# A change to a kernel

A Trainium2 kernel in raw Bass for eight cores. Each change is traced through the code before it is run; then its result is given, and at the end why.

## The inputs

From the reference program:

~~~python
kernel_name = 'mk_hybrid_d2_jaxref_r8_1127d9'
~~~

The reference program's inputs, by name, type and shape, before any split over the cores:

~~~text
L0_attn_a_resid_pre: float32 [8, 256, 256]
L0_attn_a_Wq: float32 [2048, 256]
L0_attn_a_Wk: float32 [2048, 256]
L0_attn_a_Wv: float32 [2048, 256]
L0_attn_a_Wo: float32 [256, 2048]
L0_attn_b_attn_norm_w: float32 [256]
L0_attn_b_Wq: float32 [256, 256]
L0_attn_b_Wk: float32 [256, 256]
L0_attn_b_Wv: float32 [256, 256]
L0_attn_b_Wg: float32 [256, 256]
L0_attn_b_Wo: float32 [256, 256]
L0_attn_b_conv_wq: float32 [256, 4]
L0_attn_b_conv_wk: float32 [256, 4]
L0_attn_b_conv_wv: float32 [256, 4]
L0_attn_b_gnorm_w: float32 [32]
L0_attn_b_mlp_norm_w: float32 [256]
L0_attn_b_W_gate: float32 [256, 704]
L0_attn_b_W_down: float32 [352, 256]
L0_ffn_router_w: float32 [16, 256]
L0_ffn_w_gate: float32 [16, 256, 176]
L0_ffn_w_up: float32 [16, 256, 176]
L0_ffn_w_down: float32 [16, 176, 256]
L0_ffn_sh_gate: float32 [256, 704]
L0_ffn_sh_up: float32 [256, 704]
L0_ffn_sh_down: float32 [704, 256]
L0_ffn_sh_gate_w: float32 [256, 1]
L1_attn_a_Wq: float32 [2048, 256]
L1_attn_a_Wk: float32 [2048, 256]
L1_attn_a_Wv: float32 [2048, 256]
L1_attn_a_Wg: float32 [2048, 256]
L1_attn_a_Wo: float32 [256, 2048]
L1_attn_a_Ws1: float32 [16, 256]
L1_attn_a_Ws2: float32 [1024, 16]
L1_attn_a_bs2: float32 [1024]
L1_attn_a_g_norm_weight: float32 [128]
L1_attn_b_norm_w: float32 [256]
L1_attn_b_select_proj_w: float32 [256, 256]
L1_attn_b_select_proj_b: float32 [256]
L1_attn_b_select_gate: float32 [256]
L1_attn_b_x_proj_w: float32 [384, 256]
L1_attn_b_dt_proj_w: float32 [256, 128]
L1_attn_b_dt_proj_b: float32 [256]
L1_attn_b_A_log: float32 [256, 128]
L1_attn_b_D_param: float32 [256]
L1_attn_b_out_proj_w: float32 [256, 256]
L1_ffn_gate_w: float32 [8, 256]
L1_ffn_w1: float32 [8, 176, 256]
L1_ffn_w2: float32 [8, 256, 176]
L1_ffn_w3: float32 [8, 176, 256]
L1_ffn_sw1: float32 [352, 256]
L1_ffn_sw2: float32 [256, 352]
L1_ffn_sw3: float32 [352, 256]
~~~

## The kernel

This version passes the check below. Parts that the changes do not touch are left out, as marked.

~~~python
from contextlib import ExitStack
import numpy as np
import concourse.bass as bass
from concourse import mybir
F32 = mybir.dt.float32
BF16 = mybir.dt.bfloat16
F32R = mybir.dt.float32r
ALU = mybir.AluOpType
ACT = mybir.ActivationFunctionType
AX = mybir.AxisListType.X
P = 128
CORES = 8
S, D = 256, 256
KC = D // P
CT = S // P
LN_EPS = 1e-5
CAUSAL = S + P
class Chain:
    def __init__(self, eng, sem):
        self.eng, self.sem, self.k = eng, sem, 0
    def mark(self, ins):
        ins.then_inc(self.sem, 1)
        self.k += 1
    def wait(self, carrier=None):
        self.eng.wait_ge(self.sem, self.k)
        if carrier is not None:
            self.eng.memset(carrier, 0.0)
    def link(self, ins, carrier=None):
        self.mark(ins)
        self.wait(carrier)
# ... lines 31 to 65 left out
class Shared:
    def __init__(self, nc, ctx, dram):
# ... lines 68 to 70 left out
        self.xn = sb("xn", [P, CT, D])
        self.xT = sb("xT", [P, KC, S])
        self.bn = sb("bn", [P, CT, 6])
        self.moments = sb("moments", [P, CT, 2])
        self.var_eps, self.rstd = sb("var_eps", [P, CT]), sb("rstd", [P, CT])
        self.minus_half = sb("minus_half", [P, 64])
        self.ident = sb("ident", [P, P])
# ... lines 78 to 85 left out
        return self.sems[-1]
    def end_block(self):
# ... lines 88 to 96 stand in the diff
    chain.wait()
# ... lines 98 to 108 stand in the diff
def pe_three(nc, bank, highs, lows, start, stop, **kw):
    nc.tensor.matmul(bank, highs[0], highs[1], start=start, stop=False, **kw)
    nc.tensor.matmul(bank, highs[0], lows[1], start=False, stop=False, **kw)
    return nc.tensor.matmul(bank, lows[0], highs[1], start=False, stop=stop, **kw)
def pool_low(nc, value, high, low):
    return nc.gpsimd.tensor_tensor(low, value, high.bitcast(F32), ALU.subtract)
def pe_features(nc, src, ident, banks, done):
    for kc in range(KC):
        for j in range(CT):
            last = nc.tensor.transpose(banks[kc][:, j * P:(j + 1) * P], src[:, j, kc * P:(kc + 1) * P], ident[:, :])
        last.then_inc(done, 1)
def pe_stay_busy(nc, sh, bank, source, products):
    for _ in range(products):
        nc.tensor.matmul(bank, sh.ident[:, :], source[:, :, :], start=True, stop=True, skip_group_check=True)
def load_block(nc, sh, following):
    x_in, cleared, ident_ready = sh.sem("x_in"), sh.sem("ld_cleared"), sh.sem("ld_ident")
    own, var_ready, rstd_ready = sh.sem("ld_own"), sh.sem("ld_var"), sh.sem("ld_rstd")
    with nc.Block() as block:
# ... lines 127 to 131 left out
        def _(pool):
            nc.gpsimd.memset(sh.minus_half[:, :], -0.5).then_inc(cleared, 1)
            nc.gpsimd.memset(sh.ident[:, :], 0.0).then_inc(cleared, 1)
            nc.gpsimd.memset(sh.identb[:, :], 0.0).then_inc(cleared, 1)
            pool.wait_ge(cleared, 3)
            for m in (sh.ident, sh.identb):
                nc.gpsimd.affine_select(out=m[:, :], in_=m[:, :], compare_op=ALU.not_equal, fill=1.0, base=0,
                                        pattern=[[-1, P]], channel_multiplier=1).then_inc(ident_ready, 1)
            pool_rstd(nc, sh, pool, var_ready, rstd_ready)
# ... lines 141 to 147 stand in the diff
        def _(sp):
            sp.dma_start(sh.dram["out"].rearrange("(j p) d -> p j d", p=P), sh.x[:, :, :]).then_inc(sh.out_done, 16)
# ... lines 150 to 156 left out
def l0_attention_block(nc, sh, loads, following):
    d = sh.dram
    H, DH = A0_HEADS, 128
# ... lines 160 to 163 left out
    SPLIT = 6
# ... lines 165 to 168 left out
    qk_high, qk_low, vo_high, vo_low = s("qk_high"), s("qk_low"), s("vo_high"), s("vo_low")
    qk_done, v_done, q_ready, k_ready, v_ready = s("qk_done"), s("v_done"), s("q_ready"), s("k_ready"), s("v_ready")
# ... lines 171 to 177 stand in the diff
        w = loads.w.rearrange("p r (a m) -> p r a m", a=4)
        w_h, w_l = (sb(f"w_{n}", [P, SPLIT, 4, D], F32R) for n in "hl")
# ... lines 180 to 188 left out
        zb = ps("z_bank", [P, 2, S])
# ... lines 190 to 200 left out
        def _(pe):
# ... lines 202 to 211 left out
            def project_v(pair, j):
                h = 2 * pair
                both = lambda w_, kc: w_[:, h % SPLIT:h % SPLIT + 2, 2, kc * P:(kc + 1) * P]
# ... lines 215 to 223 left out
            def scores(h):
# ... lines 225 to 228 left out
                for half, (c0, c1) in enumerate(QCOLS):
                    last = nc.tensor.matmul(score[h % 2][:, c0:c1], q[:, h % 2, half * P:(half + 1) * P],
                                            k[:, h % 2, 0:(half + 1) * P], start=True, stop=True, skip_group_check=True)
                last.then_inc(scores_done, 1)
            def turn(h):
                pe.wait_ge(probs_ready, h + 1)
                for blk in range(CAUSAL // P):
                    last = nc.tensor.transpose(score[h % 2][:, blk * P:(blk + 1) * P],
                                               probs[:, h % 2, blk * P:(blk + 1) * P], sh.ident[:, :])
                last.then_inc(turned, 1)
            def values(h):
# ... lines 240 to 243 left out
                nc.tensor.matmul(zb[:, 0, :], v[:, h // 2 % 2, 0, h % 2, :], probsT[:, h % 2, 0:S], start=True, stop=False,
                                 skip_group_check=True)
                nc.tensor.matmul(zb[:, 0, P:S], v[:, h // 2 % 2, 1, h % 2, :], probsT[:, h % 2, S:CAUSAL], start=False, stop=True,
                                 skip_group_check=True).then_inc(z_done, 1)
            def output(h):
                pe.wait_ge(z_ready, h + 1)
                pe.wait_ge(vo_low, h + 1)
                for j in range(CT):
# ... lines 252 to 261 stand in the diff
            scores(0)
# ... lines 263 to 265 left out
            for h in range(H):
                if h + 1 < H:
                    scores(h + 1)
                else:
                    pe.wait_ge(v_ready, H // 2 - 1)
                    pe_stay_busy(nc, sh, vb[H // 2 % 2][:, :, :], sh.xT, 3)
# ... lines 272 to 279 left out
            pe_stay_busy(nc, sh, vb[H // 2 % 2][:, :, :], sh.xT, 1)
            output(H - 1)
            pe_stay_busy(nc, sh, zb[:, :, :], sh.xT, 4)
        @block.scalar
        def _(act):
            def high_qk(h):
# ... lines 286 to 288 left out
                nc.scalar.activation(w_h[:, h % SPLIT, 0:2, :], w[:, h % RING, 0:2, :], ACT.Copy).then_inc(qk_high, 1)
            def high_vo(h):
                if h >= SPLIT:
                    act.wait_ge(wo_done, h - SPLIT + 1)
                nc.scalar.activation(w_h[:, h % SPLIT, 2:4, :], w[:, h % RING, 2:4, :], ACT.Copy).then_inc(vo_high, 1)
            def take_qk(h):
# ... lines 295 to 297 left out
                nc.scalar.activation(q[:, h % 2, :], qkb[h % 2][:, 0, :], ACT.Copy, scale=SCALE).then_inc(q_ready, 1)
                nc.scalar.activation(k[:, h % 2, :], qkb[h % 2][:, 1, :], ACT.Copy).then_inc(k_ready, 1)
            def take_v(pair):
# ... lines 301 to 303 left out
                nc.scalar.activation(v[:, pair % 2, :, :, :], vb[pair % 2][:, :, :].rearrange("p j (a e) -> p j a e", a=2),
                                     ACT.Copy).then_inc(v_ready, 1)
# ... lines 306 to 315 left out
            for kc in range(KC):
                act.wait_ge(xT_banked, kc + 1)
                nc.scalar.activation(x_h[:, kc, :], qkb[kc][:, 0, :], ACT.Copy).then_inc(xT_ready, 1)
                nc.scalar.activation(sh.xT[:, kc, :], qkb[kc][:, 0, :], ACT.Copy).then_inc(xT_ready, 1)
# ... lines 320 to 330 left out
            for h in range(H):
# ... lines 332 to 336 left out
                if h + 1 < H:
# ... lines 338 to 343 stand in the diff
                pool.wait_ge(qk_high, h + 1)
# ... lines 345 to 362 left out
            pool_rstd(nc, sh, pool, var_ready, rstd_ready)
        @block.vector
        def _(dve):
            chain = Chain(dve, own)
# ... lines 367 to 393 left out
            def take_z(h):
                dve.wait_ge(z_done, h + 1)
                if h >= 2:
                    dve.wait_ge(wo_done, h - 1)
                nc.vector.tensor_copy(z_h[:, h % 2, :], zb[:, 0, :]).then_inc(z_high, 1)
                dve.wait_ge(z_high, h + 1)
                nc.vector.tensor_tensor(z_l[:, h % 2, :], zb[:, 0, :], z_h[:, h % 2, :].bitcast(F32),
# ... lines 401 to 410 left out
            for h in range(H):
# ... lines 412 to 420 left out
                if h + 1 < H:
# ... lines 422 to 428 stand in the diff
    loads.router, loads.router_in = loads.constant(router, [P, KC, experts + 1])
# ... lines 430 to 432 left out
def ffn_block(nc, sh, loads, following, tag, weights, experts, top, n_tiles, gated):
    E, T = experts, n_tiles
    R = E + 1
    AHEAD = 4
    BANKS, RING = 5, FFN_RING
# ... lines 438 to 446 left out
    gu_high, gu_low, down_high, down_low = s("gu_high"), s("gu_low"), s("down_high"), s("down_low")
# ... lines 448 to 453 stand in the diff
        GU = 2 * KC * P
# ... lines 455 to 462 left out
        probs, rest = sb("probs", [P, CT, E + pad]), sb("rest", [P, CT, E + pad])
# ... lines 464 to 468 left out
        bcast = [ps(f"bcast{i}", [P, 2 * S]) for i in range(2)]
# ... lines 470 to 476 left out
        def _(sp):
            for t in range(RING, T):
# ... lines 479 to 483 left out
        def _(pe):
# ... lines 485 to 495 left out
            def broadcast(t):
                if t >= 2:
                    pe.wait_ge(hidden_done, t - 1)
                nc.tensor.matmul(bcast[t % 2][:, 0:S], onehot[:, t * P:(t + 1) * P], shares[:, :],
                                 start=True, stop=True).then_inc(bcast_done, 1)
            def project(t):
                pe.wait_ge(down_low, t + 1)
                pe.wait_ge(hidden_low, t + 1)
                for j in range(CT):
# ... lines 505 to 514 stand in the diff
                for kc in range(KC):
                    last = nc.tensor.matmul(logits[:, j, :], sh.xT[:, kc, j * P:(j + 1) * P], rt[:, kc, :],
                                            start=kc == 0, stop=kc == KC - 1, skip_group_check=True)
# ... lines 518 to 531 left out
            for t in range(T):
                if t and t + AHEAD < T:
                    gate_up(t + AHEAD)
                if t + 3 < T:
                    broadcast(t + 3)
                project(t)
            pe_stay_busy(nc, sh, bcast[T % 2][:, :], sh.xT, 3 if following.first else 0)
        @block.scalar
        def _(act):
            def high_gate_up(t):
# ... lines 542 to 544 left out
                nc.scalar.activation(gu_h[:, t % BANKS, :], w[:, t % RING, 0:GU], ACT.Copy).then_inc(gu_high, 1)
# ... lines 546 to 550 left out
            def high_hidden(t):
                act.wait_ge(hidden_done, t + 1)
                if t >= HIDDEN:
                    act.wait_ge(down_done, t - HIDDEN + 1)
                nc.scalar.activation(hidden_h[:, t % HIDDEN, :], hidden[:, t % HIDDEN, :], ACT.Copy).then_inc(hidden_high, 1)
            high_gate_up(0)
            for kc in range(KC):
                act.wait_ge(xT_banked, kc + 1)
                nc.scalar.activation(sh.xT[:, kc, :], gu[kc][:, 0, :], ACT.Copy).then_inc(xT_ready, 1)
                nc.scalar.activation(x_h[:, kc, :], gu[kc][:, 0, :], ACT.Copy).then_inc(xT_ready, 1)
# ... lines 561 to 567 left out
            for t in range(T):
                if t + BANKS < T:
                    high_gate_up(t + BANKS)
                if t + 1 < T:
# ... lines 572 to 577 stand in the diff
            nc.gpsimd.memset(probs[:, :, :], -1.0).then_inc(init, 1)
            if not gated:
# ... lines 580 to 584 left out
            for t in range(T):
                low_gate_up(t)
            pool_rstd(nc, sh, pool, var_ready, rstd_ready)
        @block.vector
        def _(dve):
            chain = Chain(dve, own)
            link = chain.link
# ... lines 592 to 605 left out
            def split_down(t):
                dve.wait_ge(*w_in[t])
                if t >= DOWN:
                    dve.wait_ge(down_done, t - DOWN + 1)
# ... lines 610 to 624 left out
            nc.vector.tensor_tensor(logit[:, :, 0:E], logits[:, :, 0:E], wide(top1[:, :], E), ALU.subtract).then_inc(shifted, 1)
# ... lines 626 to 644 left out
            if gated:
                link(nc.vector.tensor_tensor(share[:, :, 0:E], share[:, :, 0:E], wide(inv[:, :], E), ALU.mult))
                link(nc.vector.tensor_scalar(left[:, :, E], exps[:, :, E], 1.0, None, ALU.add))
                link(nc.vector.reciprocal(share[:, :, E], left[:, :, E]))
            link(nc.vector.tensor_copy(parts[:, :, 0:R], share[:, :, :]))
            link(nc.vector.tensor_tensor(left[:, :, :], share[:, :, :], parts[:, :, 0:R], ALU.subtract))
            link(nc.vector.tensor_copy(parts[:, :, R:2 * R], left[:, :, :]))
# ... lines 652 to 663 left out
            for t in range(T):
                if t + 2 < T:
                    weigh(t + 2)
                if t + 1 < T:
                    low_hidden(t + 1)
                while split < min(T, t + AHEAD + 1, 2 * t + 4):
                    split_down(split)
                    split += 1
# ... lines 672 to 678 stand in the diff
    c = loads.constant
    loads.cols, loads.cols_in = c(d["rt_cols"], [P, KC, 3 * RT_TAPS + 2])
# ... lines 681 to 689 left out
def retention_block(nc, sh, loads, following):
    H, DK, TAPS, EPS, MT = RT_HEADS, D // RT_HEADS, RT_TAPS, 1e-5, RT_MT
# ... lines 692 to 700 left out
    a_done, a_ready, oT_done, oT_ready, o_done = s("a_done"), s("a_ready"), s("oT_done"), s("oT_ready"), s("o_done")
# ... lines 702 to 708 stand in the diff
        wqkvg, wo, w_gate, w_down = loads.wqkvg, loads.wo, loads.w_gate, loads.w_down
# ... lines 710 to 725 left out
        hh = sb("hh", [P, CT, D])
        act_g = sb("act_g", [P, MT, S])
        A, Bk, C, E = ps("A"), ps("B"), ps("C"), ps("D")
        score = [Bk[:, 0, 0:CAUSAL], Bk[:, 1, 0:CAUSAL], C[:, 0, 0:CAUSAL], C[:, 1, 0:CAUSAL]]
        block = ctx.enter_context(nc.Block())
        both = lambda bank: bank[:, :, 0:S]
# ... lines 732 to 736 left out
        def _(pe):
# ... lines 738 to 780 left out
            def values(h):
                pe.wait_ge(a_ready, h + 1)
                m, i = divmod(h, HT)
                for kb in range(CT):
                    queries = (slice(0, S), slice(S, CAUSAL))[kb]
                    last = nc.tensor.matmul(E[:, m, kb * P:S], v[:, kb, m, i * P:(i + 1) * P], ad[:, h % 4, queries],
                                            start=i == 0 and kb == 0, stop=i == HT - 1 and kb == CT - 1,
                                            skip_group_check=True)
# ... lines 789 to 797 left out
            pe_stay_busy(nc, sh, Bk[:, 0, :], sh.xT, 1)
            pe.wait_ge(oT_ready, KC)
            for m in range(KC):
                for j in range(CT):
                    last = nc.tensor.transpose(A[:, j, m * P:(m + 1) * P], oT[:, m, j * P:(j + 1) * P], sh.ident[:, :])
            last.then_inc(o_done, 1)
            pe_stay_busy(nc, sh, E[:, 0, :], sh.xT, 6)
# ... lines 805 to 808 left out
            for j in range(CT):
                for kc in range(KC):
                    last = nc.tensor.matmul(C[:, j, 0:D], featT[:, kc, j * P:(j + 1) * P], wo[:, kc, :],
# ... lines 812 to 817 stand in the diff
            pe.wait_ge(*loads.w_gate_in)
            pe.wait_ge(*loads.w_down_in)
            for t, bank in enumerate((A, Bk, C)):
                for a in range(2):
                    for kc in range(KC):
# ... lines 823 to 833 stand in the diff
        def _(act):
# ... lines 835 to 843 left out
            squares_of(sh.xn, 0)
# ... lines 845 to 847 left out
            for kc in range(KC):
                last = nc.scalar.activation(sh.xT[:, kc, :], A[:, kc, 0:S], ACT.Copy, scale=cols[:, kc, 12:13])
            last.then_inc(xT_ready, 1)
            for a, bank in enumerate((Bk, C, E)):
                act.wait_ge(proj_done, a + 1)
                nc.scalar.activation(raw[:, a, :, TAPS - 1:TAPS - 1 + S], both(bank), ACT.Copy).then_inc(raw_ready, 1)
# ... lines 854 to 856 left out
            nc.scalar.activation(gate[:, :, :], both(A), ACT.Silu).then_inc(g_ready, 1)
            act.wait_ge(init, 2)
            for j in range(CT):
                act.wait_ge(v_done, j + 1)
                heads = v[:, j, :, :].rearrange("p m (i s) -> p m i s", i=HT)[:, :, :, 0:DK]
                nc.scalar.activation(heads, E[:, j, 0:D].rearrange("p (m i e) -> p m i e", m=KC, i=HT),
                                     ACT.Silu).then_inc(v_ready, 1)
            for m in range(KC):
                act.wait_ge(oT_done, m + 1)
                nc.scalar.activation(oT[:, m, :], E[:, m, 0:S], ACT.Copy).then_inc(oT_ready, 1)
            act.wait_ge(o_done, 1)
            nc.scalar.activation(square[:, :, :], both(A), ACT.Square).then_inc(sq_done, 1)
            act.wait_ge(turned_done, KC)
            nc.scalar.activation(featT[:, :, :], both(Bk), ACT.Copy).then_inc(turned_ready, 1)
            act.wait_ge(h_ready, 1)
            squares_of(hh, 2)
            act.wait_ge(turned_done, 2 * KC)
            for kc in range(KC):
                last = nc.scalar.activation(featT[:, kc, :], Bk[:, kc, 0:S], ACT.Copy, scale=cols[:, kc, 13:14])
            last.then_inc(turned_ready, 1)
# ... lines 877 to 882 stand in the diff
            def root(n, width):
# ... lines 884 to 887 left out
            for m in range(KC):
                for i in range(TAPS):
                    last = nc.gpsimd.tensor_scalar(taps[:, m, i, :], sh.ident[:, :], cols[:, m, 2 * TAPS + i:2 * TAPS + i + 1],
# ... lines 891 to 901 left out
            pool_rstd(nc, sh, pool, var_ready, rstd_ready)
        @block.vector
        def _(dve):
            chain = Chain(dve, own)
            def mean_square(width, count):
                nc.vector.tensor_scalar(ms[:, 0:width], ms[:, 0:width] if width > CT else squares[:, :], 1.0 / count, EPS,
                                        ALU.mult, ALU.add).then_inc(ms_ready, 1)
# ... lines 909 to 918 left out
            for a in range(2):
                dve.wait_ge(raw_ready, a + 1)
                for i in range(TAPS):
                    for m in range(KC):
# ... lines 923 to 926 left out
                        else:
                            ins = nc.vector.scalar_tensor_tensor(out=conv[:, a, m, :], in0=shifted, scalar=tap,
# ... lines 929 to 934 left out
            for a, bank in enumerate((Bk, C)):
# ... lines 936 to 940 left out
                nc.vector.tensor_tensor(flat(turned[:, a, :, :]), flat(turned[:, a, :, :]), flat(sines[:, :, :]),
                                        ALU.add).then_inc(rot_ready, 1)
# ... lines 943 to 949 left out
            chain.mark(nc.vector.tensor_tensor(gate[:, :, :], gate[:, :, :],
                                               gnw[:, :].rearrange("p (a e) -> p a e", a=1).broadcast_to([P, CT, D]), ALU.mult))
            dve.wait_ge(sq_done, 2)
            chain.link(nc.vector.tensor_reduce(ms[:, :], flat(square[:, :, :]).rearrange("p (g e) -> p g e", e=DK),
                                               AX, ALU.add))
            mean_square(CT * H, DK)
            chain.link(nc.vector.tensor_tensor(og[:, :, :], both(A), gate[:, :, :], ALU.mult))
# ... lines 957 to 960 left out
            dve.wait_ge(wo_done, 1)
            nc.vector.tensor_tensor(hh[:, :, :], sh.xn[:, :, :], both(C), ALU.add).then_inc(h_ready, 1)
            dve.wait_ge(sq_done, 3)
            dve.wait_ge(h_ready, 1)
# ... lines 965 to 976 stand in the diff
    loads.ws1, loads.ws1_in = loads.constant(d["a1_ws1"], [P, KC, A1_LOW])
# ... lines 978 to 983 left out
def l1_attention_block(nc, sh, loads, following):
    d = sh.dram
    H, DH, M, R = A1_HEADS, 128, A1_SLOTS, A1_LOW
    CLAMP, EPS = 32.0, 1e-5
    RA = R + 1
    RING = A1_RING
    SPLIT = 3
    WV, WO, W_END = 2 * D, 4 * D, 5 * D
# ... lines 992 to 1007 left out
    o_done, squares_done, ms_ready, rms_ready, og_ready = (
# ... lines 1009 to 1015 stand in the diff
        w, ws1, ws2, rope, masks, gn = loads.w, loads.ws1, loads.ws2, loads.rope, loads.masks, loads.gn
# ... lines 1017 to 1040 left out
        qk_bank, vg_bank, oT_bank, a_bank, w2_bank, o_bank, slot_bank, out_bank = (
# ... lines 1042 to 1057 left out
        def _(pe):
# ... lines 1059 to 1068 left out
            def project_vg(h, j):
# ... lines 1070 to 1072 left out
                both = lambda w_, kc: w_[:, h % SPLIT, WV:WO].rearrange("p (a k m) -> p a k m", a=2, k=KC)[:, :, kc, :]
                tokens = slice(j * P, (j + 1) * P)
                for kc in range(KC):
                    last = pe_three(nc, vg[:, j, :, :], (x_h[:, kc, tokens], both(w_h, kc)),
                                    (x_l[:, kc, tokens], both(w_l, kc)), kc == 0, kc == KC - 1,
                                    skip_group_check=True)
# ... lines 1079 to 1088 left out
            def slot_sums(h):
# ... lines 1090 to 1095 left out
                nc.tensor.matmul(sumb[:, 1, :], ones[:, :], es(h)[:, 0, :], start=False, stop=True,
                                 skip_group_check=True).then_inc(sum_done, 1)
# ... lines 1098 to 1106 left out
            def scores(h):
# ... lines 1108 to 1110 left out
                causal_products(a_bank, qk[:, h % 2, 1, :], qk[:, h % 2, 0, :]).then_inc(a_done, 1)
# ... lines 1112 to 1133 left out
            def o_products(h):
# ... lines 1135 to 1138 left out
                for half in range(CT):
                    for kb in range(half + 1):
                        last = nc.tensor.matmul(o_bank[:, half * DH:(half + 1) * DH], key_block(w2, half, kb),
                                                v[:, h % 2, kb, :], start=kb == 0, stop=kb == half, skip_group_check=True)
                last.then_inc(o_done, 1)
            def turn_o(h):
# ... lines 1145 to 1147 left out
                for j in range(CT):
                    last = nc.tensor.transpose(oTb[:, j * P:(j + 1) * P], og[:, j, :], sh.ident[:, :])
                last.then_inc(oT_done, 1)
            def output(h):
                pe.wait_ge(oT_ready, h + 1)
                pe.wait_ge(wo_low, h + 1)
                for j in range(CT):
# ... lines 1155 to 1164 stand in the diff
                last = nc.tensor.matmul(o_bank[0:R, 0:S], ws1[:, kc, :], sh.xT[:, kc, :], start=kc == 0, stop=kc == KC - 1)
            last.then_inc(low_done, 1)
# ... lines 1167 to 1178 left out
            for t in range(H + 2):
# ... lines 1180 to 1183 left out
                if t == H + 1:
                    pe_stay_busy(nc, sh, vg_bank[:, :], sh.xT, 1)
                if 1 <= t <= H:
                    w2_products(t - 1)
                if t == H:
                    pe_stay_busy(nc, sh, vg_bank[:, :], sh.xT, 1)
# ... lines 1190 to 1212 left out
        def _(act):
            HALF = DH // 2
            def swap_qk(h):
# ... lines 1216 to 1219 left out
                nc.scalar.activation(swapped[HALF:DH, :, :], pair[0:HALF, :, :], ACT.Copy).then_inc(qk_swapped, 1)
            def take_v(h):
                act.wait_ge(vg_done, h + 1)
                nc.scalar.activation(v[:, h % 2, :, :], vg[:, :, 0, :], ACT.Copy).then_inc(v_ready, 1)
# ... lines 1224 to 1232 left out
            def take_esT(h):
                act.wait_ge(esT_done, h + 1)
                nc.scalar.activation(esT[:, h % 2, :], esTb, ACT.Copy).then_inc(esT_ready, 1)
            def high(h):
# ... lines 1237 to 1239 left out
                nc.scalar.activation(w_h[:, h % SPLIT, :], w[:, h % RING, 0:WO], ACT.Copy).then_inc(w_high, 1)
# ... lines 1241 to 1243 left out
            def take_wT(h):
                act.wait_ge(wT_done, h + 1)
                nc.scalar.activation(wT[:, :], wTb, ACT.Copy).then_inc(wT_ready, 1)
# ... lines 1247 to 1254 left out
            def take_oT(h):
                act.wait_ge(oT_done, h + 1)
                if h:
                    act.wait_ge(wo_done, h)
                nc.scalar.activation(oT_h[:, :], oTb, ACT.Copy, scale=gn_half[:, 0:1]).then_inc(oT_high, 1)
            def high_wo(h):
                if h >= SPLIT:
                    act.wait_ge(wo_done, h - SPLIT + 1)
                nc.scalar.activation(wo_h[:, h % SPLIT, :], w[:, h % RING, WO:W_END], ACT.Copy).then_inc(wo_high, 1)
            high(0)
            for kc, bank in enumerate((qk_bank, vg_bank)):
                act.wait_ge(xT_banked, kc + 1)
                nc.scalar.activation(sh.xT[:, kc, :], bank[:, 0:S], ACT.Copy).then_inc(xT_ready, 1)
                nc.scalar.activation(x_h[:, kc, :], bank[:, 0:S], ACT.Copy).then_inc(xT_ready, 1)
# ... lines 1269 to 1271 left out
            nc.scalar.activation(low[0:R, :], o_bank[0:R, 0:S], ACT.Copy).then_inc(low_ready, 1)
# ... lines 1273 to 1279 left out
            for t in range(H + 2):
# ... lines 1281 to 1297 left out
                if 1 <= t <= H:
# ... lines 1299 to 1304 stand in the diff
            nc.gpsimd.memset(ones[:, :], 1.0).then_inc(init, 1)
# ... lines 1306 to 1338 left out
        def _(dve):
# ... lines 1340 to 1349 left out
            def sum_qk(h):
                dve.wait_ge(qk_cosed, h + 1)
                dve.wait_ge(qk_sined, h + 1)
                nc.vector.tensor_tensor(qk[:, h % 2, :, :], cosed[:, :, :], swapped[:, :, :], ALU.add).then_inc(qk_ready, 1)
            def take_g(h):
# ... lines 1355 to 1357 left out
                nc.vector.scalar_tensor_tensor(out=gate[:, h % 2, :, :], in0=tanh[:, :, :],
                                               scalar=1.0, in1=vg[:, :, 1, :], op0=ALU.add, op1=ALU.mult).then_inc(g_ready, 1)
# ... lines 1360 to 1384 left out
            def mean_square(h):
                dve.wait_ge(squares_done, h + 1)
                nc.vector.tensor_scalar(ms[:, :], squares[:, :], 1.0 / DH, EPS, ALU.mult, ALU.add).then_inc(ms_ready, 1)
# ... lines 1388 to 1409 left out
            for t in range(H + 2):
                if t < H:
                    take_sums(t)
                    masked(t, a_bank, a, 0, a_done, a_ready)
# ... lines 1414 to 1430 left out
                    gate_o(t - 1)
# ... lines 1432 to 1438 stand in the diff
    d, loads = sh.dram, Loads(sh.block_inputs)
# ... lines 1440 to 1449 left out
def ssm_block(nc, sh, loads, following):
    NS, G, RN, PARTS = SS_STATES, SS_GROUPS, SS_ROWS, SS_PARTS
    ROWS = PARTS * RN
    PAIRS = NS // 2
    DEEP, SLOTS, BANKS, CROWS = 4, 2, 2, 6
    LAG = 3
    by_turning = lambda k: k >= 4 and k % 3 != 0
    direct = [k for k in range(PAIRS) if not by_turning(k)]
    products = lambda k: sum(j <= k for j in direct)
    turns = lambda k: k + 1 - products(k)
    EPS, FAR, LEAST = 1e-6, 1e25, 1e-22
# ... lines 1461 to 1475 left out
    scaled, dbu_turned = s("scaled"), s("dbu_turned")
# ... lines 1477 to 1482 stand in the diff
        w_sel, w_delta, w_bc, w_dt, w_out = loads.w_sel, loads.w_delta, loads.w_bc, loads.w_dt, loads.w_out
# ... lines 1484 to 1501 left out
        b_rows, spare, y = [ps(f"b_rows{i}") for i in range(BANKS)], ps("spare"), ps("y")
# ... lines 1503 to 1505 left out
        UNITS = [(b_rows[0], 0, 0), (b_rows[1], 1, 0), (y, 0, 2), (spare, 1, 2)]
# ... lines 1507 to 1522 left out
        def _(pe):
# ... lines 1524 to 1549 left out
            for m in range(KC):
                last = nc.tensor.matmul(step[:, m, :], w_dt[:, m * P:(m + 1) * P], delta[:, :], start=True, stop=True,
                                        skip_group_check=True)
# ... lines 1553 to 1566 left out
            for _ in range(2):
                last = nc.tensor.matmul(dbu[1][:, 0, :, :], sh.ident[:, :], sh.xT[:, :, :], start=True, stop=True,
                                        skip_group_check=True)
# ... lines 1570 to 1590 left out
            def spread_b(n):
                k = direct[n]
                pe.wait_ge(packed_ready, 1 if 2 * k < 2 * RN else 2)
                if n >= BANKS:
                    pe.wait_ge(dbu_ready, n - BANKS + 1)
                for i in range(2):
                    g, r = divmod(2 * k + i, RN)
                    last = nc.tensor.matmul(b_rows[n % BANKS][:, i, :], onehot[:, r, :], packed[:, g, :],
                                            start=True, stop=True, skip_group_check=True)
                last.then_inc(b_spread, 1)
            def add(k):
# ... lines 1602 to 1606 left out
                for i in range(2):
                    for m in range(KC):
                        last = nc.tensor.matmul(y[:, m, :], sh.ident[:, :], hc[:, k % DEEP, i, m, :],
                                                start=k == 0 and i == 0 and m == 0, stop=k == PAIRS - 1 and i == 1,
                                                skip_group_check=True)
# ... lines 1612 to 1614 left out
            for k in range(PAIRS):
                if k + 1 in direct:
                    spread_b(direct.index(k + 1))
                if by_turning(k):
                    turn(k)
                if k >= LAG:
# ... lines 1621 to 1632 stand in the diff
        def _(act):
            for j in range(CT):
                last = nc.scalar.activation(square[:, j, :], sh.xn[:, j, :], ACT.Square, accum_out=squares[:, j:j + 1])
# ... lines 1636 to 1640 left out
            for kc in range(KC):
                last = nc.scalar.activation(sh.xT[:, kc, :], x_turned[:, kc, 0, :], ACT.Copy, scale=cols[:, kc, 0:1])
# ... lines 1643 to 1649 left out
            nc.scalar.activation(delta[:, :], y[:, 0, :], ACT.Copy).then_inc(delta_ready, 1)
            nc.scalar.activation(warm[:, :], gated_bias[:, :], ACT.Exp)
            def high(b):
                bank, _, g0 = UNITS[2 * b]
                act.wait_ge(bc_done, 2 * b + 1)
                nc.scalar.activation(packed[:, g0:g0 + 2, :], bank[0:ROWS, :, :], ACT.Copy).then_inc(high_ready, 1)
# ... lines 1656 to 1662 left out
            def take_c(c):
                bank, _, g0 = UNITS[2 * c + 1]
                act.wait_ge(bc_done, 2 * c + 2)
                nc.scalar.activation(c_source[:, g0:g0 + 2, :], bank[0:RN, :, :], ACT.Copy).then_inc(c_taken, 1)
# ... lines 1667 to 1677 left out
            nc.scalar.activation(bT[:, :, :], b_turned, ACT.Copy).then_inc(bT_ready, 1)
# ... lines 1679 to 1688 left out
            def take_u():
                act.wait_ge(uT_done, 1)
                nc.scalar.activation(uT[:, :, :], u_turned, ACT.Copy).then_inc(uT_ready, 1)
            def scale(k):
# ... lines 1693 to 1697 left out
                for i in range(2):
                    for half in range(CT):
                        last = nc.scalar.activation(scaled_u[:, turns(k) % 2, i, half, :], uT[:, half, :], ACT.Copy,
# ... lines 1701 to 1703 left out
            for k in range(PAIRS):
# ... lines 1705 to 1709 left out
                    scale(k + 2)
                if k == 0:
# ... lines 1712 to 1717 stand in the diff
            nc.gpsimd.tensor_tensor(rr[:, :], ms[:, :], sh.minus_half[:, 0:CT], ALU.pow).then_inc(r_ready, 1)
            for k in range(PAIRS):
# ... lines 1720 to 1727 left out
            pool_rstd(nc, sh, pool, var_ready, rstd_ready)
        @block.vector
        def _(dve):
            chain = Chain(dve, own)
            link = chain.link
            dve.wait_ge(sq_done, 1)
            nc.vector.tensor_scalar(ms[:, :], squares[:, :], 1.0 / D, EPS, ALU.mult, ALU.add).then_inc(ms_ready, 1)
# ... lines 1735 to 1737 left out
            for j in range(CT):
                last = nc.vector.tensor_scalar(normal[:, j, :], sh.xn[:, j, :], rr[:, j:j + 1], None, ALU.mult)
# ... lines 1740 to 1759 left out
            for m in range(KC):
                nc.vector.tensor_scalar(z[:, m, :], step[:, m, :], cols[:, m, 3:4], None, ALU.add).then_inc(dt_in, 1)
# ... lines 1762 to 1768 left out
            nc.vector.tensor_scalar(flat(w1[:, :, :]), flat(e[:, :, :]), 1.0, None, ALU.add).then_inc(dt_sum, 1)
# ... lines 1770 to 1784 left out
            def product(k):
# ... lines 1786 to 1793 left out
                nc.vector.tensor_tensor(
# ... lines 1795 to 1797 left out
                    ALU.mult).then_inc(dbu_ready, 1)
            def scan(k):
# ... lines 1800 to 1803 left out
                else:
                    dve.wait_ge(dbu_ready, products(k))
                if k >= DEEP:
                    dve.wait_ge(hc_ready, k - DEEP + 1)
                nc.vector.tensor_tensor_scan(state[:, i, :, :, :].rearrange("p i k t -> p (i k t)"),
                                             decay[:, i, :, :, :].rearrange("p i k t -> p (i k t)"),
                                             dbu[k % SLOTS][:, :, :, :].rearrange("p i k t -> p (i k t)"),
                                             0.0, ALU.mult, ALU.add).then_inc(state_ready, 1)
            last_rows(0)
            product(0)
            for k in range(PAIRS):
                if k + 1 in direct and not by_turning(k):
                    product(k + 1)
                scan(k)
                if k + 2 in direct and by_turning(k + 1):
# ... lines 1819 to 1830 left out
            for m in range(KC):
                last = nc.vector.scalar_tensor_tensor(out=yT[:, m, :], in0=hsT[:, m, :], scalar=cols[:, m, 4:5],
# ... lines 1833 to 1839 stand in the diff
    return np.where(key[None, :] > query, np.float32(-1e33), key[None, :].astype(np.float32)).astype(np.float32)
# ... lines 1841 to 1844 left out
def pack_rest(i):
# ... lines 1846 to 1851 left out
    out["a1_ws2"] = np.concatenate([g["Ws2"].T, g["bs2"].reshape(1, -1)], 0)
    out["a1_w"] = np.concatenate([head_rows(g["Wq"], 16), head_rows(g["Wk"], 16), head_rows(g["Wv"], 16),
                                  head_rows(g["Wg"], 16), head_out(g["Wo"], 16)], 2)
    out["a1_ws1"] = rows_in(g["Ws1"].T)
# ... lines 1856 to 1933 left out
        sh = Shared(nc, ctx, d)
# ... lines 1935 to 1968 left out
~~~

## The check

Each version is built for the chip and then run in the instruction-level simulator with its race detector on. The run must end, and the outputs must be finite and agree with the reference within bounds. A version can fail by a data race, a semaphore race, a deadlock, NaN or inf, wrong values, a read of memory that it has not written, or a refusal by the build. The simulator fills memory that was never written with NaN and refuses most reads of bytes that still belong to an earlier tile.

## Change 1, to the kernel above

~~~diff
--- before.py
+++ after.py
@@ -88,9 +88,9 @@
         self.nc.clear_and_free_semaphores(self.sems)
         self.sems = []
         self.nc.all_engine_barrier()
-def dve_layer_norm(nc, sh, dve, chain, var_ready, rstd_ready):
+def dve_layer_norm(nc, sh, dve, chain, x, var_ready, rstd_ready):
     for j in range(CT):
-        chain.mark(nc.vector.bn_stats(sh.bn[:, j, :], sh.x[:, j, :]))
+        chain.mark(nc.vector.bn_stats(sh.bn[:, j, :], x[:, j, :]))
     chain.wait(carrier=sh.scratch[:, :])
     for j in range(CT):
         chain.mark(nc.vector.bn_aggr(sh.moments[:, j, :], sh.bn[:, j, :]))
@@ -98,11 +98,12 @@
     nc.vector.tensor_scalar(sh.var_eps[:, :], sh.moments[:, :, 1], LN_EPS, None, ALU.add).then_inc(var_ready, 1)
     dve.wait_ge(rstd_ready, 1)
     for j in range(CT):
-        chain.mark(nc.vector.tensor_scalar(sh.xn[:, j, :], sh.x[:, j, :], sh.moments[:, j, 0:1], sh.rstd[:, j:j + 1],
+        chain.mark(nc.vector.tensor_scalar(sh.xn[:, j, :], x[:, j, :], sh.moments[:, j, 0:1], sh.rstd[:, j:j + 1],
                                            ALU.subtract, ALU.mult))
-def dve_finish(nc, sh, dve, chain, out, var_ready, rstd_ready):
-    chain.link(nc.vector.tensor_tensor(sh.x[:, :, :], sh.x[:, :, :], out, ALU.add))
-    dve_layer_norm(nc, sh, dve, chain, var_ready, rstd_ready)
+def pe_residual(nc, sh, out):
+    nc.tensor.matmul(out, sh.ident[:, :], sh.x[:, :, :], start=True, stop=False, skip_group_check=True)
+def act_finish(nc, sh, out, taken):
+    nc.scalar.activation(sh.x[:, :, :], out, ACT.Copy).then_inc(taken, 1)
 def pool_rstd(nc, sh, pool, var_ready, rstd_ready):
     pool.wait_ge(var_ready, 1)
     nc.gpsimd.tensor_tensor(sh.rstd[:, :], sh.var_eps[:, :], sh.minus_half[:, 0:CT], ALU.pow).then_inc(rstd_ready, 1)
@@ -141,7 +142,7 @@
         @block.vector
         def _(dve):
             dve.wait_ge(x_in, 16)
-            dve_layer_norm(nc, sh, dve, Chain(dve, own), var_ready, rstd_ready)
+            dve_layer_norm(nc, sh, dve, Chain(dve, own), sh.x, var_ready, rstd_ready)
 def store_block(nc, sh):
     with nc.Block() as block:
         @block.sync
@@ -171,7 +172,7 @@
     scores_done, top_ready, exps_done = s("scores_done"), s("top_ready"), s("exps_done")
     inv_ready, probs_ready, turned, probsT_ready = s("inv_ready"), s("probs_ready"), s("turned"), s("probsT_ready")
     z_done, z_high, z_ready, wo_done = s("z_done"), s("z_high"), s("z_ready"), s("wo_done")
-    own, var_ready, rstd_ready = s("own"), s("var"), s("rstd")
+    own, var_ready, rstd_ready, x_taken = s("own"), s("var"), s("rstd"), s("x_taken")
     with ExitStack() as ctx:
         sb = lambda name, shape, dt=F32: ctx.enter_context(nc.sbuf_tensor(f"a0_{name}", shape, dt))
         ps = lambda name, shape: ctx.enter_context(nc.psum_tensor(f"a0_{name}", shape, F32))
@@ -252,10 +253,10 @@
                     tokens = slice(j * P, (j + 1) * P)
                     last = pe_three(nc, out[:, j, :], (z_h[:, h % 2, tokens], w_h[:, h % SPLIT, 3, :]),
                                     (z_l[:, h % 2, tokens], w_l[:, h % SPLIT, 3, :]),
-                                    h == 0 and j == 0, h == H - 1, skip_group_check=True)
+                                    False, h == H - 1, skip_group_check=True)
                 last.then_inc(wo_done, 1)
             pe_features(nc, sh.xn, sh.ident, (qkb[0][:, 0, :], qkb[1][:, 0, :]), xT_banked)
-            pe_stay_busy(nc, sh, zb[:, :, :], sh.xn, 1)
+            pe_residual(nc, sh, out[:, :, :])
             pe.wait_ge(xT_ready, 2 * KC)
             pe.wait_ge(x_low, 1)
             project_qk(0)
@@ -338,6 +339,8 @@
                     softmax(h + 1)
                 if h % 2 and h + 2 < H:
                     take_v((h + 2) // 2)
+            act.wait_ge(wo_done, H)
+            act_finish(nc, sh, out[:, :, :], x_taken)
         @block.gpsimd
         def _(pool):
             def low_qk(h):
@@ -422,7 +425,7 @@
                     invert(h + 1)
                 take_z(h)
             dve.wait_ge(wo_done, H)
-            dve_finish(nc, sh, dve, chain, out[:, :, :], var_ready, rstd_ready)
+            dve_layer_norm(nc, sh, dve, chain, out[:, :, :], var_ready, rstd_ready)
 FFN_RING = 6
 def ffn_loads(sh, weights, router, sel, experts, n_tiles):
     loads = Loads(sh.ffn_inputs)
@@ -448,6 +451,7 @@
     gu_done, silu_done, act_done, bcast_done = s("gu_done"), s("silu_done"), s("act_done"), s("bcast_done")
     hidden_done, hidden_high, hidden_low = s("hidden_done"), s("hidden_high"), s("hidden_low")
     down_done, own, init, var_ready, rstd_ready = s("down_done"), s("own"), s("init"), s("var"), s("rstd")
+    x_taken = s("x_taken")
     with ExitStack() as ctx:
         sb = lambda name, shape, dt=F32: ctx.enter_context(nc.sbuf_tensor(f"{tag}_{name}", shape, dt))
         ps = lambda name, shape, dt=F32: ctx.enter_context(nc.psum_tensor(f"{tag}_{name}", shape, dt))
@@ -505,10 +509,10 @@
                     cols = slice(j * P, (j + 1) * P)
                     last = pe_three(nc, out[:, j, :], (hidden_h[:, t % HIDDEN, cols], down_h[:, t % DOWN, :]),
                                     (hidden_l[:, t % HIDDEN, cols], down_l[:, t % DOWN, :]),
-                                    t == 0 and j == 0, t == T - 1, skip_group_check=True)
+                                    False, t == T - 1, skip_group_check=True)
                 last.then_inc(down_done, 1)
             pe_features(nc, sh.xn, sh.ident, (gu[0][:, 0, :], gu[1][:, 0, :]), xT_banked)
-            pe_stay_busy(nc, sh, bcast[1][:, :], sh.xn, 1)
+            pe_residual(nc, sh, out[:, :, :])
             pe.wait_ge(xT_ready, 2 * KC)
             pe.wait_ge(*loads.router_in)
             for j in range(CT):
@@ -572,6 +576,8 @@
                     high_hidden(t + 1)
                 if t + AHEAD < T:
                     silu(t + AHEAD)
+            act.wait_ge(down_done, T)
+            act_finish(nc, sh, out[:, :, :], x_taken)
         @block.gpsimd
         def _(pool):
             nc.gpsimd.memset(parts[:, :, :], 0.0).then_inc(init, 1)
@@ -672,7 +678,7 @@
                 if t + AHEAD < T:
                     activate(t + AHEAD)
             dve.wait_ge(down_done, T)
-            dve_finish(nc, sh, dve, chain, out[:, :, :], var_ready, rstd_ready)
+            dve_layer_norm(nc, sh, dve, chain, out[:, :, :], var_ready, rstd_ready)
 RT_HEADS, RT_TAPS, RT_MT = 8, 4, 3
 def retention_loads(sh):
     d, loads = sh.dram, Loads(sh.block_inputs)
@@ -702,7 +708,7 @@
     og_ready, turned_done, turned_ready = s("og_ready"), s("turned_done"), s("turned_ready")
     wo_done, h_ready = s("wo_done"), s("h_ready")
     gate_done, act_ready, hidden_ready, down_done = s("gate_done"), s("act_ready"), s("hidden_ready"), s("down_done")
-    own, var_ready, rstd_ready = s("own"), s("var"), s("rstd")
+    own, var_ready, rstd_ready, x_taken = s("own"), s("var"), s("rstd"), s("x_taken")
     with ExitStack() as ctx:
         sb = lambda name, shape, dt=F32: ctx.enter_context(nc.sbuf_tensor(f"rt_{name}", shape, dt))
         ps = lambda name: ctx.enter_context(nc.psum_tensor(f"rt_{name}", [P, 2, 2 * S], F32))
@@ -812,6 +818,7 @@
                                             start=kc == 0, stop=kc == KC - 1)
             last.then_inc(wo_done, 1)
             pe_stay_busy(nc, sh, E[:, 0, :], sh.xT, 3)
+            pe.wait_ge(h_ready, 1)
             pe.wait_ge(normed, 2)
             turn(normal, Bk, turned_done)
             pe.wait_ge(turned_ready, 2)
@@ -823,11 +830,14 @@
                         last = nc.tensor.matmul(bank[:, a, 0:S], w_gate[:, a, kc, t * P:(t + 1) * P], featT[:, kc, :],
                                                 start=kc == 0, stop=kc == KC - 1)
                 last.then_inc(gate_done, 1)
+            for j in range(CT):
+                nc.tensor.matmul(E[:, j, 0:D], sh.ident[:, :], sh.x[:, j, :], start=True, stop=False, skip_group_check=True)
+                nc.tensor.matmul(E[:, j, 0:D], sh.ident[:, :], hh[:, j, :], start=False, stop=False, skip_group_check=True)
             for t in range(MT):
                 pe.wait_ge(hidden_ready, t + 1)
                 for j in range(CT):
                     last = nc.tensor.matmul(E[:, j, 0:D], act_g[:, t, j * P:(j + 1) * P], w_down[:, t, :],
-                                            start=t == 0, stop=t == MT - 1, skip_group_check=True)
+                                            start=False, stop=t == MT - 1, skip_group_check=True)
             last.then_inc(down_done, 1)
             pe_stay_busy(nc, sh, A[:, 0, :], sh.xT, 4)
         @block.scalar
@@ -877,6 +887,8 @@
             for t, bank in enumerate((A, Bk, C)):
                 act.wait_ge(gate_done, t + 1)
                 nc.scalar.activation(act_g[:, t, :], bank[:, 0, 0:S], ACT.Silu).then_inc(act_ready, 1)
+            act.wait_ge(down_done, 1)
+            act_finish(nc, sh, both(E), x_taken)
         @block.gpsimd
         def _(pool):
             nc.gpsimd.memset(raw[:, :, :, 0:TAPS - 1], 0.0).then_inc(init, 1)
@@ -965,12 +977,11 @@
             mean_square(CT, D)
             dve.wait_ge(r_ready, 3)
             scale_rows(hh)
-            chain.link(nc.vector.tensor_tensor(sh.x[:, :, :], sh.x[:, :, :], hh[:, :, :], ALU.add))
             for t, bank in enumerate((A, Bk, C)):
                 dve.wait_ge(act_ready, t + 1)
                 nc.vector.tensor_tensor(act_g[:, t, :], act_g[:, t, :], bank[:, 1, 0:S], ALU.mult).then_inc(hidden_ready, 1)
             dve.wait_ge(down_done, 1)
-            dve_finish(nc, sh, dve, chain, both(E), var_ready, rstd_ready)
+            dve_layer_norm(nc, sh, dve, chain, both(E), var_ready, rstd_ready)
 A1_HEADS, A1_RING, A1_SLOTS, A1_LOW = 16, 6, 64, 16
 def l1_attention_loads(sh):
     d, loads = sh.dram, Loads(sh.block_inputs)
@@ -1009,7 +1020,7 @@
         s("o_done"), s("squares_done"), s("ms_ready"), s("rms_ready"), s("og_ready"))
     oT_done, oT_high, oT_ready, wo_done = s("oT_done"), s("oT_high"), s("oT_ready"), s("wo_done")
     wo_high, wo_low = s("wo_high"), s("wo_low")
-    own, var_ready, rstd_ready = s("own"), s("var"), s("rstd")
+    own, var_ready, rstd_ready, x_taken = s("own"), s("var"), s("rstd"), s("x_taken")
     with ExitStack() as ctx:
         sb = lambda name, shape, dt=F32: ctx.enter_context(nc.sbuf_tensor(f"a1_{name}", shape, dt))
         ps = lambda name: ctx.enter_context(nc.psum_tensor(f"a1_{name}_bank", [P, 2 * S], F32))
@@ -1155,10 +1166,10 @@
                     tokens = slice(j * P, (j + 1) * P)
                     last = pe_three(nc, out[:, j, :], (oT_h[:, tokens], wo_h[:, h % SPLIT, :]),
                                     (oT_l[:, tokens], wo_l[:, h % SPLIT, :]),
-                                    h == 0 and j == 0, h == H - 1, skip_group_check=True)
+                                    False, h == H - 1, skip_group_check=True)
                 last.then_inc(wo_done, 1)
             pe_features(nc, sh.xn, sh.ident, (qk_bank, vg_bank), xT_banked)
-            pe_stay_busy(nc, sh, a_bank[:, :], sh.xn, 1)
+            pe_residual(nc, sh, out)
             pe.wait_ge(xT_ready, 2 * KC)
             pe.wait_ge(*loads.ws1_in)
             for kc in range(KC):
@@ -1299,6 +1310,8 @@
                     high_wo(t - 1)
                 if t + 1 < H:
                     take_esT(t + 1)
+            act.wait_ge(wo_done, H)
+            act_finish(nc, sh, out, x_taken)
         @block.gpsimd
         def _(pool):
             nc.gpsimd.memset(low[:, :], 1.0).then_inc(init, 1)
@@ -1432,7 +1445,7 @@
                 if t + 1 < H:
                     take_g(t + 1)
             dve.wait_ge(wo_done, H)
-            dve_finish(nc, sh, dve, chain, out, var_ready, rstd_ready)
+            dve_layer_norm(nc, sh, dve, chain, out, var_ready, rstd_ready)
 SS_STATES, SS_GROUPS, SS_ROWS = 128, 4, 32
 SS_PARTS = 3
 def ssm_loads(sh):
@@ -1477,6 +1490,7 @@
     dbu_ready, state_ready, hc_ready, last_hc, added = (
         s("dbu_ready"), s("state_ready"), s("hc_ready"), s("last_hc"), s("added"))
     y_ready, proj_out, own, var_ready, rstd_ready = s("y_ready"), s("proj_out"), s("own"), s("var"), s("rstd")
+    x_taken = s("x_taken")
     with ExitStack() as ctx:
         sb = lambda name, shape, dt=F32: ctx.enter_context(nc.sbuf_tensor(f"ss_{name}", shape, dt))
         ps = lambda name: ctx.enter_context(nc.psum_tensor(f"ss_{name}", [P, 2, S], F32))
@@ -1621,12 +1635,14 @@
                     add(k - LAG)
             for k in range(PAIRS - LAG, PAIRS):
                 add(k)
+            pe.wait_ge(dbu_ready, len(direct))
+            pe_residual(nc, sh, b_rows[0][:, :, :])
             pe.wait_ge(y_ready, 1)
             pe.wait_ge(*loads.w_out_in)
             for j in range(CT):
                 for kc in range(KC):
                     last = nc.tensor.matmul(b_rows[0][:, j, :], yT[:, kc, j * P:(j + 1) * P], w_out[:, kc, :],
-                                            start=kc == 0, stop=kc == KC - 1, skip_group_check=True)
+                                            start=False, stop=kc == KC - 1, skip_group_check=True)
             last.then_inc(proj_out, 1)
             pe_stay_busy(nc, sh, spare[:, :, :], sh.xT, 4)
         @block.scalar
@@ -1712,6 +1728,8 @@
                     high(1)
                 if k == 2:
                     mid(1)
+            act.wait_ge(proj_out, 1)
+            act_finish(nc, sh, b_rows[0][:, :, :], x_taken)
         @block.gpsimd
         def _(pool):
             pool.wait_ge(ms_ready, 1)
@@ -1833,7 +1851,7 @@
                                                       in1=y[:, m, :], op0=ALU.mult, op1=ALU.add)
             last.then_inc(y_ready, 1)
             dve.wait_ge(proj_out, 1)
-            dve_finish(nc, sh, dve, chain, b_rows[0][:, :, :], var_ready, rstd_ready)
+            dve_layer_norm(nc, sh, dve, chain, b_rows[0][:, :, :], var_ready, rstd_ready)
 def alibi_keys():
     key = np.concatenate([np.arange(P), np.arange(S)])
     query = np.arange(P)[:, None] + np.concatenate([np.zeros(P), np.full(S, P)])[None, :]
~~~

### Trace

1. Diff, in order.
- Norm helpers: `dve_layer_norm` takes its source `x` as an argument. `dve_finish` is replaced by `pe_residual` (identity matmul, `start=True, stop=False`) and `act_finish` (PSUM to `sh.x`, increments `taken`).
- Load block: passes `sh.x`.
- L0: adds `x_taken`; `out` is seeded by `pe_residual` in place of a busy product; `start` becomes False; ACT and DVE tails change.
- FFN: same on `out`, `down_done`.
- Retention: `h_ready` wait added; E is seeded from `sh.x` and `hh`; `start=False`; the DVE add into `sh.x` is removed; tails on E.
- L1 attention: same on `out`, `wo_done`.
- SSM: wait on `dbu_ready`, seed in `b_rows[0]`, `start=False`, tails on `proj_out`.

2. Load block. `dve_layer_norm(nc, sh, dve, Chain(dve, own), sh.x, ...)` reads the same tile behind `dve.wait_ge(x_in, 16)`. Nothing changes there.

3. L0 seed: is the accumulation still right? `out[:, j, :]` has j = 0, 1 and D = 256, so 2 × 256 × 4 = 2048 bytes, one bank. `nc.tensor.matmul(out, sh.ident[:, :], sh.x[:, :, :], start=True, ...)` writes all 512 columns on 128 partitions. ident.T @ x is x. At h = 0, j = 0 the first product now has start False and adds; so do j = 1, a middle head and h = H - 1. The Trainium skill's PSUM page says a matmul without the first flag adds where the written bit is set. All 512 columns are set by the seed. Another `start=True` in that bank would spoil it; the printed busy products name `vb` and `zb`. The seed is F32 by F32, the operand types already used by `pe_stay_busy`. It closes on the printed writers.

4. Who writes `sh.x` before the seed? At L0 it is the load, ahead of the block; later it is `act_finish` in the preceding block. `end_block` ends with `self.nc.all_engine_barrier()`. Within L0, ACT writes `sh.x` only after `act.wait_ge(wo_done, H)`. Matmuls finish in program order, so the seed has finished reading by then. There is no hazard on `sh.x`.

5. `x_taken`: is an increment without a waiter harmful? It is raised once per block and nothing waits on it. It comes from `s(...)`, like the others, and is cleared at block end. DVE does not read `sh.x` in the tail; it reads `out`. This is neither a deadlock nor a semaphore mismatch on the printed lines.

6. L0 tail. ACT: `act.wait_ge(wo_done, H)`, then `nc.scalar.activation(sh.x[:, :, :], out, ACT.Copy)`, reading 512 fp32 columns of the `out` bank on all four quadrants. DVE: `dve.wait_ge(wo_done, H)`, then `bn_stats(sh.bn[:, j, :], x[:, j, :])` for j = 0, 1 with x = `out[:, :, :]`. Are the two engines ordered? Both are released by the same value, H. ACT increments only `x_taken`, which DVE never waits on; DVE increments `own` and `var_ready`, which the ACT tail never waits on. So no edge runs either way.

7. Does it matter that both only read? The Trainium skill's PSUM page says two engines on one bank and quadrant at once raise a collision, ScalarE read with VectorE read included, and that colliding readers mostly get wrong data. ACT streams 512 elements; DVE starts with 256 in the same bank, both directly after the same increment. The overlap is therefore the ordinary schedule. The later `tensor_scalar(sh.xn[:, j, :], x[:, j, :], ...)` also reads the bank, behind `rstd_ready`, which says nothing about ACT. Before the change DVE alone read `out` and made `sh.x`. This suspicion stays open as a fault.

8. FFN. The seed replaces a product into `bcast[1]`. `out[:, j, :]` for t = 0 and j = 0, 1, through t = T - 1, adds with start False. Router logits use `start=kc == 0` after the seed; the line that places `logits` is left out, so nothing is decided there. The tail repeats step 6 with `down_done` at T on both engines and no link.

9. Retention seed. E is [P, 2, 512] fp32: 4096 bytes, two banks. For each j a `start=True` product of `sh.x[:, j, :]`, then `hh[:, j, :]` with start False, then t = 0, 1, 2 add. The result is x + hh + the down products, the sum that DVE formed before. Is `hh` ready? DVE increments `h_ready` on the `hh` write and PE now has `pe.wait_ge(h_ready, 1)`. The earlier readers of E are `oT` copies on ACT, and PE waits `oT_ready` to KC before this. The removed `chain.link` carried only DVE's own wait, and `Chain.k` stays consistent because mark and wait count together. The values close.

10. Retention tail. ACT reads `both(E)`, columns 0:256 of both banks, after `down_done` 1. DVE reads j = 0 first, after the same wait, so both can start in bank j = 0. The pattern is that of step 6.

11. L1 attention. `out[:, j, :]` accumulates 16 heads and the seed supplies the bits. The busy product into `a_bank` goes away; it was filler. Views placed on `out_bank` are left out, so another early writer cannot be judged. ACT and DVE both wait `wo_done` at H = 16, then both read `out`.

12. SSM. `direct` is k = 0 to 3 and the multiples of 3 from 6 to 63: 4 + 20 = 24. Every product ends in `.then_inc(dbu_ready, 1)`, so 24 means that the last read of a `b_rows` bank is over. Only then does PE seed `b_rows[0]`, [P, 2, 256], one bank. The output products add at (j, kc) = (0, 0) to (1, 1) with start False. DVE products do not wait on this seed, so no cycle forms. The tail once more has ACT and DVE released by `proj_out` 1 and reading the same bank.

13. Weighing. The seeds, counts and waits hold on the printed lines, and no operand is illegal for its engine. What remains is the paired unordered read of one PSUM bank by ScalarE and VectorE in each of the five block kinds, met first at the end of the first block after the load. It is present on every schedule. The doubt is whether the check counts two reads as a conflict; the skill counts them as one. The forecast is a PSUM bank conflict.

Verdict before the run: it fails with a data race (chance of passing: 42 in 100).

### Result

The version failed with a data race.

~~~text
PsumBankConflict: PSUM bank conflict (core 0): Activation READ(a0_out) and the earlier DVE READ(a0_out) both use PSUM bank 7, partitions 0-31, and nothing orders them: the earlier instruction is DVE instruction #171 and engine Activation is only synchronized with DVE instructions through #169.
Prior Instruction I-1544 : DVE BNStats out=[dt.float32@bn_set+6:[[12, 128], [1, 6]]] in=[dt.float32@a0_out_set+256:[[512, 128], [1, 256]]]  update:S[a0_own]++1
Current Instruction I-1092 : ACT Activation wait:S[a0_wo_done]>=16 out=[dt.float32@x_set:[[512, 128], [1, 512]]] in=[dt.float32@a0_out_set:[[512, 128], [1, 512]], 0, 1, 0] func=ActivationFunctionType.Copy  update:S[a0_x_taken]++1
~~~

## Trying a fix

Steps 6 and 7 found it: the copy of `a0_out` waits only for `a0_wo_done` at 16, while DVE #171 is `bn_stats` for j = 1 (offset 256), and Activation is ordered through #169 only. DVE must wait for `x_taken` in all five tails.

~~~diff
--- before.py
+++ after.py
@@ -426,4 +426,5 @@
                 take_z(h)
             dve.wait_ge(wo_done, H)
+            dve.wait_ge(x_taken, 1)
             dve_layer_norm(nc, sh, dve, chain, out[:, :, :], var_ready, rstd_ready)
 FFN_RING = 6
@@ -679,4 +680,5 @@
                     activate(t + AHEAD)
             dve.wait_ge(down_done, T)
+            dve.wait_ge(x_taken, 1)
             dve_layer_norm(nc, sh, dve, chain, out[:, :, :], var_ready, rstd_ready)
 RT_HEADS, RT_TAPS, RT_MT = 8, 4, 3
@@ -982,4 +984,5 @@
                 nc.vector.tensor_tensor(act_g[:, t, :], act_g[:, t, :], bank[:, 1, 0:S], ALU.mult).then_inc(hidden_ready, 1)
             dve.wait_ge(down_done, 1)
+            dve.wait_ge(x_taken, 1)
             dve_layer_norm(nc, sh, dve, chain, both(E), var_ready, rstd_ready)
 A1_HEADS, A1_RING, A1_SLOTS, A1_LOW = 16, 6, 64, 16
@@ -1446,4 +1449,5 @@
                     take_g(t + 1)
             dve.wait_ge(wo_done, H)
+            dve.wait_ge(x_taken, 1)
             dve_layer_norm(nc, sh, dve, chain, out, var_ready, rstd_ready)
 SS_STATES, SS_GROUPS, SS_ROWS = 128, 4, 32
@@ -1852,4 +1856,5 @@
             last.then_inc(y_ready, 1)
             dve.wait_ge(proj_out, 1)
+            dve.wait_ge(x_taken, 1)
             dve_layer_norm(nc, sh, dve, chain, b_rows[0][:, :, :], var_ready, rstd_ready)
 def alibi_keys():
~~~

Each `x_taken` count arrives when the ACT copy completes, so every DVE read of the accumulated bank, including the final `tensor_scalar`, follows it. ACT waits there only for PE, whose needed DVE work precedes the new wait, so no cycle appears. The count is 1 per block on a block-local semaphore. The remaining risk is a second fault, likely in left-out bank placement such as `logits` beside a seed, which would spoil the accumulation. Chance of passing: 84 in 100.

The patched version passed the check.

The run confirms that waiting for `x_taken` in all five tails clears the conflict, and the check found no second fault; it was not run on a chip. The patch cures the fault: every tail read of the accumulated result by DVE now follows the ACT copy. It gives up any overlap of that copy with `bn_stats`, and puts the copy ahead of the norm. The waits were tested together, so none is proven alone. The "must" before the patch is too strict: an order the other way, with ACT waiting for DVE's last read of the bank, would also keep the two readers apart. The PE seeds stay.

## Why change 1 failed

The deciding rule is on the Trainium skill's PSUM page: two engines on one bank and quadrant at once collide, reads against reads included. The page measured an error status and mostly wrong data for colliding readers, so a run on a chip would suffer the same if the reads overlap, which is likely here; not run. Before the change `dve_finish` read `out` on DVE alone.

The trace in hindsight. The forecast was right. Steps 6 and 7 decided it, and the result settles the doubt left in step 13: the check does count two reads.

One sentence of step 9 is too narrow: the `oT` copies are not the only earlier readers of E, since ACT also reads E in the `raw` copy at a = 2 and in the `Silu` copies into `v`. ACT issues those before the `oT` copies, so the wait on `oT_ready` covers them and the step's conclusion stands.

Steps 8 and 11 left the `logits` and `out_bank` placements open because those lines are not printed. The patched version leaves `pe_residual` and its seeds as they were and passed, so no such clash showed in the simulator. The message names only the first attention block; the tails in steps 8 and 10 to 12 have the same shape and received the same wait, and the check found no conflict there.

To carry over. When a change makes a second engine read a PSUM result that another engine already reads, look for an order between the two readers, by a wait or a chain of waits, because a shared wait on the producer orders neither against the other, and two reads of one bank and quadrant collide when they overlap in time.
